# A change to a kernel

A Trainium2 kernel in raw Bass. Each change is traced through the code before it is run; then its result is given, and at the end why.

## The inputs

From the reference program:

~~~python
kernel_name = 'mk_gnn_preln_d1_gnn_r8_4a04e2'
_drawn_inputs = setup_inputs
def setup_inputs(seed: int=0):
    np.random.seed(seed)
    _w = jnp.asarray
    def _rec_inputs():
        import jax
        import jax.numpy as jnp
        _gk = jax.random.key(seed)
        x = -0.0003713 + 1 * jax.random.normal(jax.random.fold_in(_gk, 1), (12500, 128), jnp.float32)
        src = jax.random.randint(jax.random.fold_in(_gk, 2), (200000,), 0, 12500, jnp.int32)
        dst = jnp.minimum((12500 * jax.random.uniform(jax.random.fold_in(_gk, 3), (200000,)) ** 2.0).astype(jnp.int32), 99999)
        _o = jnp.argsort(dst, stable=True)
        src = src[_o]
        dst = dst[_o]
        edge_type_4 = jax.random.randint(jax.random.fold_in(_gk, 12), (200000,), 0, 4, jnp.int32)
        return (x, src, dst, edge_type_4)
    x, src, dst, edge_type_4 = _rec_inputs()
    def _L0_gnn_setup():
        import jax, jax.numpy as jnp
        import numpy as np
        N_NODES = 12500
        N_EDGES = 75000
        IN_FEATS = 128
        OUT_FEATS = 128
        N_ETYPES = 4
        key = jax.random.key(seed)
        k_x, k_ei, k_et, k_w, k_b = jax.random.split(key, 5)
        x = jax.random.normal(k_x, (N_NODES, IN_FEATS), dtype=jnp.float32)
        edge_index = jax.random.randint(k_ei, (2, N_EDGES), 0, N_NODES, dtype=jnp.int64)
        edge_types = jax.random.randint(k_et, (N_EDGES,), 0, N_ETYPES, dtype=jnp.int64)
        W = jax.random.normal(k_w, (N_ETYPES, IN_FEATS, OUT_FEATS), dtype=jnp.float32) * (1.0 / np.sqrt(IN_FEATS))
        b = jax.random.normal(k_b, (N_ETYPES, OUT_FEATS), dtype=jnp.float32) * 0.01
        return {'x': x, 'edge_index': edge_index, 'edge_types': edge_types, 'W': W, 'b': b}
    _L0_gnn_all = _L0_gnn_setup()
    _L0_gnn_in = {k: v for k, v in _L0_gnn_all.items() if k in ('W', 'b')}
    del _L0_gnn_all
    return {'x': x, 'src': src, 'dst': dst, 'edge_type_4': edge_type_4, 'L0_gnn_W': _L0_gnn_in['W'], 'L0_gnn_b': _L0_gnn_in['b']}
def setup_inputs(seed=0):
    import zlib
    import numpy as np
    out = dict(_drawn_inputs(seed))
    spreads = {}
    factors = {'L0_gnn_b': 2.754}
    for name, (base, spread) in spreads.items():
        noise = np.random.default_rng([zlib.crc32(name.encode()), seed]).standard_normal(out[name].shape)
        drawn = base * np.exp(spread * noise) if base else spread * noise
        out[name] = jnp.asarray(drawn.astype(out[name].dtype))
    for name, factor in factors.items():
        out[name] = (out[name] * factor).astype(out[name].dtype)
    return out
~~~

## The kernel

This version passes the check below. Parts that the changes do not touch are left out, as marked.

~~~python
import concourse.bass as bass
import numpy as np
from concourse import mybir
F32 = mybir.dt.float32
I32 = mybir.dt.int32
ALU = mybir.AluOpType
ACT = mybir.ActivationFunctionType
AX = mybir.AxisListType
P = 128
EPS = 1e-5
SB_TILES = 8
SLOTS = 5
BANKS = 4
LAG = 3
EARLY_SBS = 15
EARLY_ROUNDS = 2
GROUP = 14
STATS_STEPS = 7
STORE_TILES = (14, 28, 42, 56, 70, 84, 94)
Y_SLOTS = 7
def gnn_program(nc, x, src, dst, etype, w, b, out, table):
    n_nodes, d = x.shape
    n_edges = src.shape[0]
    n_types = w.shape[0]
    ydim = n_types * d
    node_tiles = -(-n_nodes // P)
    full_node_tiles = n_nodes // P
    node_tail = n_nodes - full_node_tiles * P
# ... lines 29 to 31 left out
    groups = node_tiles // GROUP
    full_chunks = full_edge_tiles // P
    tail_rows = full_edge_tiles - full_chunks * P
    chunks = 2 * groups
    sb_per_chunk = P // SB_TILES
    full_sbs = edge_tiles // SB_TILES
    last_tiles = edge_tiles - full_sbs * SB_TILES
    rounds = (full_sbs - EARLY_SBS) // SLOTS
    early_tiles = EARLY_SBS * SB_TILES
    pad_dst = node_tiles * P - 1
    type_step = 1 << pad_dst.bit_length()
    assert d == P and n_types * P == 512 and node_tiles % GROUP == 0 and GROUP % Y_SLOTS == 0 and GROUP % 2 == 0
    assert BANKS == LAG + 1 and SLOTS > LAG
    assert rounds * SLOTS + EARLY_SBS == full_sbs and last_tiles and edge_tail and node_tail
    assert full_node_tiles % GROUP == GROUP - 1 and full_chunks < chunks and early_tiles <= P and pad_dst >= n_nodes and n_types * type_step < 1 << 24
    def sb(name, shape, dt=F32):
        return nc.alloc_sbuf_tensor(name, shape, dt)
    def ps(name, shape):
        return nc.alloc_psum_tensor(name, shape, F32)
    def sem(name):
        return nc.alloc_semaphore(name)
    acc = sb("acc", [P, node_tiles, d])
    table_row = sb("table_row", [P, chunks, P], I32)
    dst_col = sb("dst_col", [P, chunks, P])
    ident = sb("ident", [P, P])
    node_iota = sb("node_iota", [P, P])
    tile_base = sb("tile_base", [P, node_tiles])
    key_iota = sb("key_iota", [P, n_types, P])
    w_sb = sb("w_sb", [d, n_types, d])
    eps = sb("eps", [P, 1])
    lists = sb("lists", [P, 3 * chunks, P], I32)
# ... lines 63 to 67 left out
    lohi_sb = sb("lohi_sb", [chunks, 2, sb_per_chunk], I32)
    ranges_by_chunk = sb("ranges_by_chunk", [chunks, sb_per_chunk, 4], I32)
    ranges = sb("ranges", [1, chunks, sb_per_chunk * 4], I32)
    order = sb("order", [1, full_sbs + 1])
    store_after = sb("store_after", [1, len(STORE_TILES)], I32)
    bias = sb("bias", [P, ydim])
    stats = sb("stats", [P, GROUP, 6])
# ... lines 75 to 86 left out
    early_x = sb("early_x", [P, early_tiles, d])
# ... lines 88 to 96 left out
    early_onehot = stage[:, key_end:key_end + SB_TILES * P].rearrange("p (t n) -> p t n", n=P)
# ... lines 98 to 100 left out
    h_sums = bias[:, :].rearrange("f (t n) -> f t n", n=P)
    edge_counts = sb("edge_counts", [P, P])
    b_rows = sb("b_rows", [P, d])
    own_messages = sb("messages", [P, SLOTS - 1, SB_TILES, d])
    own_onehot = sb("onehot", [P, SB_TILES, P])
    assert d == P and SLOTS * SB_TILES <= 3 * chunks
    shared = [lists[:, k * SB_TILES:(k + 1) * SB_TILES, :].bitcast(F32) for k in range(SLOTS)]
    messages = [own_messages[:, k, :, :] for k in range(SLOTS - 1)] + [shared[SLOTS - 1]]
    onehots = [own_onehot[:, :, :]] + shared[0:SLOTS - 1]
    ps_y = ps("ps_y", [P, 2, 512])
    ps_sum = ps("ps_sum", [P, BANKS, 512])
    ps_t = ps_sum[:, BANKS - 2:BANKS, :]
    ps_i = ps("ps_i", [P, 4, P])
    ps_node = ps("ps_node", [P, P])
    ps_key = ps_i[:, :, :].rearrange("p t n -> p (t n)")
    loaded_src0 = sem("loaded_src0")
    loaded_first = sem("loaded_first")
    loaded_edges = sem("loaded_edges")
# ... lines 119 to 123 left out
    consts = sem("consts")
    own_steps = sem("own_steps")
# ... lines 126 to 135 left out
    lohi_transposed = sem("lohi_transposed")
    ranges_made = sem("ranges_made")
    ranges_ready = sem("ranges_ready")
    stats_taken = sem("stats_taken")
    mean_var_ready = sem("mean_var_ready")
    std_ready = sem("std_ready")
    rstd_ready = sem("rstd_ready")
    norm_ready = sem("norm_ready")
    h_ready = sem("h_ready")
# ... lines 145 to 159 left out
    e_used = sem("e_used")
# ... lines 161 to 163 left out
    onehot_ready = [sem(f"onehot_ready{half}") for half in range(2)]
    first_half_done = sem("first_half_done")
    pair_done = sem("pair_done")
    pair_added = sem("pair_added")
    store_after_ready = sem("store_after_ready")
    sbs_passed = sem("sbs_passed")
    stored = sem("stored")
    flat_ranges = ranges[:, :, :].rearrange("p c s -> p (c s)")
    flat_rows = table_row[:, :, :].rearrange("p c t -> p (c t)")
    flat_dst = dst_col[:, :, :].rearrange("p c t -> p (c t)")
    flat_acc = acc[:, :, :].rearrange("p n f -> p (n f)")
# ... lines 175 to 180 left out
    max_pairs = full_sbs * node_tiles + node_tiles
    def halves(tiles):
        return (0, -(-tiles // 2)), (-(-tiles // 2), tiles)
    def wait(eng, signal, value):
        if not isinstance(value, int) or value > 0:
            eng.wait_ge(signal, value)
    def load_range(eng, s):
        regs = [eng.alloc_register(f"{eng.engine.name}_{n}_{nc.next_id()}") for n in ("lo", "hi")]
        eng.reg_load(regs, flat_ranges[0:1, bass.ds(s * 4, 2)])
        return (eng.snap(regs[0], min_val=0, max_val=node_tiles - 1),
                eng.snap(regs[1], min_val=1, max_val=node_tiles), regs)
    def counter(eng, name, start=0):
        reg = eng.alloc_register(f"{eng.engine.name}_{name}")
        eng.reg_mov(reg, start)
        return reg, lambda: eng.snap(reg, min_val=start, max_val=max_pairs + start)
    def groups_of(eng, group):
        group(0, False)
        with eng.Fori(1, groups - 1) as g:
            group(g, False)
        group(groups - 1, True)
    with nc.Block() as block:
        @block.sync
        def _(sp):
# ... lines 204 to 220 left out
            def sp_group(g, tiles):
                if tiles:
                    wait(sp, loaded_x_rest, g * 16)
                    at = (g + 2) * GROUP
                    sp.dma_start(flat_acc[:, bass.ds(at * d, tiles * d)].rearrange("p (n f) -> p n f", f=d),
                                 x[bass.ds(at * P, tiles * P), :].rearrange("(n p) f -> p n f", p=P)).then_inc(loaded_x_rest, 16)
                for i in range(GROUP):
                    n = g * GROUP + i
                    sp.wait_ge(y_ready, n + 3)
                    sp.dma_start(table[bass.ds(n * P, P), :], y[:, i % Y_SLOTS, :]).then_inc(y_stored[i % Y_SLOTS], 16)
# ... lines 231 to 234 left out
            with sp.Fori(groups - 2, groups) as g:
                sp_group(g, 0)
            sp.wait_ge(ranges_made, 1)
            sp.dma_start(ranges[:, :, :], ranges_by_chunk[:, :, :].rearrange("c s k -> c (s k)")).then_inc(ranges_ready, 16)
            sp.wait_ge(store_after_ready, 1)
            at = 0
            for n, end in enumerate(STORE_TILES):
                last_touched = sp.value_load(store_after[0:1, n:n + 1], min_val=0, max_val=full_sbs + 1)
                sp.wait_ge(sbs_passed, last_touched + LAG)
                sp.dma_start(out[at * P:end * P, :].rearrange("(n p) f -> p n f", p=P), acc[:, at:end, :]).then_inc(stored, 16)
                at = end
            sp.wait_ge(sbs_passed, full_sbs + 1 + LAG)
            sp.dma_start(out[at * P:full_node_tiles * P, :].rearrange("(n p) f -> p n f", p=P),
                         acc[:, at:full_node_tiles, :]).then_inc(stored, 16)
            sp.dma_start(out[full_node_tiles * P:n_nodes, :], acc[0:node_tail, full_node_tiles, :]).then_inc(stored, 16)
            sp.wait_ge(stored, (len(STORE_TILES) + 2) * 16)
        @block.gpsimd
        def _(pool):
# ... lines 253 to 258 left out
            pool.iota(tile_base[:, :], pattern=[[P, node_tiles]], base=0, channel_multiplier=0,
                      allow_small_or_imprecise_dtypes=True).then_inc(consts, 1)
            pool.iota(key_iota[:, :, :], pattern=[[type_step, n_types], [1, P]], base=0, channel_multiplier=0,
                      allow_small_or_imprecise_dtypes=True).then_inc(consts, 1)
            run = EARLY_ROUNDS * SLOTS
            mixed = EARLY_SBS * (run + 1)
            for part, pattern, base in ((order[:, 0:EARLY_SBS], [[run + 1, EARLY_SBS]], run + 1),
                                        (order[:, EARLY_SBS:mixed].rearrange("p (i m) -> p i m", m=run),
                                         [[run + 1, EARLY_SBS], [1, run]], 1),
                                        (order[:, mixed:full_sbs + 1], [[1, full_sbs + 1 - mixed]], mixed + 1)):
                pool.iota(part, pattern=pattern, base=base, channel_multiplier=0,
                          allow_small_or_imprecise_dtypes=True).then_inc(consts, 1)
            pool.wait_ge(early_cols, 1)
            for t in range(early_tiles):
                pool.indirect_dma_start(early_x[:, t, :], None, x,
                                        bass.IndirectOffsetOnAxis(ap=src_col[:, t:t + 1], axis=0)).then_inc(early_gathered, 16)
            for k in range(Y_SLOTS):
                pool.wait_ge(y_stored[k], 16 * node_tiles // Y_SLOTS)
# ... lines 277 to 290 left out
        def _(act):
# ... lines 292 to 335 left out
            with act.Fori(0, EARLY_SBS) as i:
# ... lines 337 to 340 left out
                for t in range(SB_TILES):
                    nc.scalar.activation(e_h[:, t, :], flat_early[:, bass.ds((i * SB_TILES + t) * d, d)], ACT.Relu,
                                         bias=e_shift[:, t:t + 1], scale=e_rstd[:, t:t + 1]).then_inc(e_h_ready, 1)
                lo, hi, regs = load_range(act, i)
                with act.Fori(lo, hi):
                    p = pair()
                    act.wait_ge(key_onehot_free, p * (SB_TILES // 2) + (SB_TILES // 2 + 2))
                    nc.scalar.copy(h_sums[:, :, :], ps_y[:, 0, :].rearrange("f (t n) -> f t n", n=P))
                    nc.scalar.copy(edge_counts[:, :], ps_y[:, 1, 0:P]).then_inc(h_sums_ready, 1)
# ... lines 350 to 353 left out
        def _(dve):
# ... lines 355 to 424 left out
                    if i in index_steps:
                        index_to_f32(g, index_steps.index(i))
            groups_of(dve, dve_group)
            dve.wait_ge(lohi_transposed, 2)
            for m, op in enumerate((ALU.min, ALU.max)):
                nc.vector.tensor_reduce(lohi_sb[:, m, :], ps_t[0:chunks, m, 0:P].rearrange("c (s t) -> c s t", t=SB_TILES),
                                        AX.X, op).then_inc(own_steps, 1)
            nc.vector.memset(ranges_by_chunk[:, :, :], 0).then_inc(own_steps, 1)
            dve.wait_ge(own_steps, 3)
            nc.vector.tensor_scalar(lohi_sb[:, :, :], lohi_sb[:, :, :], P.bit_length() - 1, None,
                                    ALU.arith_shift_right).then_inc(own_steps, 1)
            dve.wait_ge(own_steps, 4)
            nc.vector.tensor_copy(ranges_by_chunk[:, :, 0], lohi_sb[:, 0, :]).then_inc(own_steps, 1)
            dve.wait_ge(own_steps, 5)
            nc.vector.tensor_scalar_add(ranges_by_chunk[:, :, 1], lohi_sb[:, 1, :], 1.0).then_inc(ranges_made, 1)
            nc.vector.memset(type_mask[:, :, :], 0.0).then_inc(own_steps, 1)
            nc.vector.memset(ps_sum[:, :, 0:d], 0.0).then_inc(pair_added, 1)
            dve.wait_ge(early_transposed, 2)
            nc.vector.tensor_copy(type_col[:, :], ps_i[:, 0, 0:early_tiles]).then_inc(own_steps, 1)
            dve.wait_ge(own_steps, 7)
            dve.wait_ge(index_cols, groups + 1)
            dve.wait_ge(consts, 8)
            nc.vector.scalar_tensor_tensor(out=key_col[:, :], in0=type_col[:, :], scalar=float(type_step),
                                           in1=dst_col[:, 0, 0:early_tiles], op0=ALU.mult, op1=ALU.add).then_inc(own_steps, 1)
            nc.vector.tensor_copy(ps_node[:, :], node_iota[:, :]).then_inc(iotas_in_psum, 1)
            nc.vector.tensor_copy(ps_key, key_iota[:, :, :].rearrange("p t n -> p (t n)")).then_inc(iotas_in_psum, 1)
            dve.wait_ge(own_steps, 8)
            dve.wait_ge(ranges_ready, 16)
            for k in range(Y_SLOTS):
                dve.wait_ge(y_stored[k], 16 * node_tiles // Y_SLOTS)
            los = flat_ranges.rearrange("p (s k) -> p s k", k=4)[:, 0:full_sbs + 1, 0]
            for n, end in enumerate(STORE_TILES):
                nc.vector.scalar_tensor_tensor(out=last_touch[:, n, :], in0=los, scalar=float(end), in1=order[:, :],
                                               op0=ALU.is_lt, op1=ALU.mult).then_inc(own_steps, 1)
            dve.wait_ge(own_steps, 8 + len(STORE_TILES))
            nc.vector.tensor_reduce(store_after[:, :], last_touch[:, :, :], AX.X, ALU.max).then_inc(store_after_ready, 1)
            dve.wait_ge(early_gathered, 16 * early_tiles)
            dve.sem_inc(key_onehot_free, 2)
            dve.wait_ge(iotas_in_psum, 2)
            pair_reg, pair = counter(dve, "pair", 1)
            p_reg, early_count = counter(dve, "early_pair")
            needed_reg = dve.alloc_register("dve_pairs_needed")
            tile_regs = [counter(dve, f"tile_{n}_before")[0] for n in range(1, LAG + 1)]
            def add_sums(q, tile_reg, ahead=0):
                tile = dve.snap(tile_reg, min_val=0, max_val=node_tiles - 1)
                dve.wait_ge(pair_added, q + ahead)
                dve.wait_ge(pair_done, q + ahead)
                at = flat_acc[:, bass.ds(tile * d, d)]
                return nc.vector.tensor_tensor(at, at, ps_sum[:, bass.ds((q + (1 + ahead)) % BANKS, 1), 0:d], ALU.add)
            def superblock(s, home, tiles, early=False):
                lo, hi, regs = load_range(dve, s)
                dve.reg_mov(needed_reg, 1)
                with dve.Fori(lo, hi) as j:
                    q = pair()
                    needed = dve.snap(needed_reg, min_val=1, max_val=max_pairs + LAG)
                    for half, (a, z) in enumerate(halves(tiles)):
                        dve.wait_ge(pair_done if half else first_half_done, needed)
                        nc.vector.scalar_tensor_tensor(
                            out=home[:, a:z, :],
                            in0=ps_node[:, :].unsqueeze(1).broadcast_to([P, z - a, P]),
                            scalar=tile_base[:, bass.ds(j, 1)],
                            in1=flat_dst[:, bass.ds(s * SB_TILES + a, z - a)].unsqueeze(2).broadcast_to([P, z - a, P]),
                            op0=ALU.add, op1=ALU.is_equal).then_inc(onehot_ready[half], 1)
                    if early:
                        p = early_count()
                        for u in range(tiles // 2):
                            dve.wait_ge(key_onehot_free, p * (tiles // 2) + (u + 1))
                            nc.vector.scalar_tensor_tensor(
                                out=key_onehot[:, u % 2, :, :],
                                in0=ps_key.unsqueeze(1).broadcast_to([P, 2, ydim]),
                                scalar=tile_base[:, bass.ds(j, 1)],
                                in1=key_col[:, bass.ds(s * SB_TILES + 2 * u, 2)].unsqueeze(2).broadcast_to([P, 2, ydim]),
                                op0=ALU.add, op1=ALU.is_equal).then_inc(key_onehot_ready, 1)
                        dve.reg_add(p_reg, p_reg, 1)
                    add_sums(q, tile_regs[LAG - 1]).then_inc(pair_added, 1)
                    for n in range(LAG - 1, 0, -1):
                        dve.reg_mov(tile_regs[n], tile_regs[n - 1])
                    dve.reg_mov(tile_regs[0], j)
                    dve.reg_add(needed_reg, pair_reg, LAG)
                    dve.reg_add(pair_reg, pair_reg, 1)
                dve.wait_ge(pair_added, pair())
                dve.sem_inc(sbs_passed, 1)
                for r in regs:
                    dve.free_register(r)
            def early_rows(i):
                for t in range(SB_TILES):
                    nc.vector.bn_stats(e_stats[:, t, :], flat_early[:, bass.ds((i * SB_TILES + t) * d, d)]).then_inc(e_stats_taken, 1)
                dve.wait_ge(e_stats_taken, (i + 1) * SB_TILES)
                dve.wait_ge(e_used, i + 1)
                nc.vector.tensor_tensor(
                    type_mask[:, :, 0:n_types], node_iota[:, 0:n_types].unsqueeze(1).broadcast_to([P, SB_TILES, n_types]),
                    type_col[:, bass.ds(i * SB_TILES, SB_TILES)].unsqueeze(2).broadcast_to([P, SB_TILES, n_types]),
                    ALU.is_equal).then_inc(e_mask_ready, 1)
                for t in range(SB_TILES):
                    nc.vector.bn_aggr(e_mean_var[:, t, :], e_stats[:, t, :]).then_inc(e_mean_var_ready, 1)
            def early_norm(i):
                dve.wait_ge(e_std_ready, i + 1)
                nc.vector.reciprocal(e_rstd[:, :], e_std[:, :]).then_inc(e_rstd_ready, 1)
                dve.wait_ge(e_rstd_ready, i + 1)
                nc.vector.scalar_tensor_tensor(out=e_shift[:, :], in0=e_mean_var[:, :, 0], scalar=-1.0,
                                               in1=e_rstd[:, :], op0=ALU.mult, op1=ALU.mult).then_inc(e_norm_ready, 1)
            with dve.Fori(0, EARLY_SBS) as i:
                s = EARLY_SBS + i * (EARLY_ROUNDS * SLOTS)
                for m in range(EARLY_ROUNDS * SLOTS):
                    superblock(s + m, onehots[m % SLOTS], SB_TILES)
                    if m == LAG:
                        early_rows(i)
                    elif m == 2 * LAG:
                        early_norm(i)
                superblock(i, early_onehot, SB_TILES, early=True)
            with dve.Fori(EARLY_SBS * EARLY_ROUNDS, rounds) as i:
                for k in range(SLOTS):
                    superblock(EARLY_SBS + i * SLOTS + k, onehots[k], SB_TILES)
            superblock(full_sbs, onehots[0], last_tiles)
            last = pair()
            for n in range(LAG):
                add_sums(last, tile_regs[LAG - 1 - n], n).then_inc(pair_added, 1)
            dve.wait_ge(pair_added, last + LAG)
            dve.sem_inc(sbs_passed, LAG)
        @block.tensor
        def _(pe):
# ... lines 546 to 589 left out
            def pairs_done_since(signal):
                pe.wait_ge(pair_done, pe.snap(first_reg, min_val=1, max_val=max_pairs + 1) + (LAG - 1))
                pe.sem_inc(signal, 1)
            def superblock(s, k, tiles, needed, frees):
                lo, hi, regs = load_range(pe, s)
                pe.reg_mov(first_reg, pair_reg)
                with pe.Fori(lo, hi):
                    q = pair()
                    pe.wait_ge(gathered[k], needed)
                    pe.wait_ge(pair_added, q)
                    for half, (a, z) in enumerate(halves(tiles)):
                        pe.wait_ge(onehot_ready[half], q)
                        for t in range(a, z):
                            ins = nc.tensor.matmul(ps_sum[:, bass.ds(q % BANKS, 1), 0:d], onehots[k][:, t, :],
                                                   messages[k][:, t, :], start=(t == 0), stop=(t == tiles - 1))
                        ins.then_inc(pair_done if half else first_half_done, 1)
                    pe.reg_add(pair_reg, pair_reg, 1)
                if frees is not None:
                    pairs_done_since(slot_free[frees])
                for r in regs:
                    pe.free_register(r)
            def early_superblock(i):
                lo, hi, regs = load_range(pe, i)
                pe.reg_mov(first_reg, pair_reg)
                with pe.Fori(lo, hi):
                    q, p = pair(), early_count()
                    pe.wait_ge(e_mask_ready, i + 1)
                    for half, (a, z) in enumerate(halves(SB_TILES)):
                        pe.wait_ge(onehot_ready[half], q)
                        for t in range(a, z):
                            ins = nc.tensor.matmul(ps_y[:, 1, 0:P], type_mask[:, t, :], early_onehot[:, t, :],
                                                   start=(t == 0), stop=(t == SB_TILES - 1))
                        if half == 0:
                            ins.then_inc(first_half_done, 1)
                    pe.wait_ge(e_h_ready, (i + 1) * SB_TILES)
                    for u in range(SB_TILES // 2):
                        pe.wait_ge(key_onehot_ready, p * (SB_TILES // 2) + (u + 1))
                        for t in range(2):
                            ins = nc.tensor.matmul(ps_y[:, 0, :], e_h[:, 2 * u + t, :], key_onehot[:, u % 2, t, :],
                                                   start=(u == 0 and t == 0), stop=(u == SB_TILES // 2 - 1 and t == 1))
                        ins.then_inc(key_onehot_free, 1)
                    pe.wait_ge(pair_added, q)
                    pe.wait_ge(h_sums_ready, p + 1)
                    for t in range(n_types):
                        nc.tensor.matmul(ps_sum[:, bass.ds(q % BANKS, 1), 0:d], h_sums[:, t, :], w_sb[:, t, :],
                                         start=(t == 0), stop=False)
                    nc.tensor.matmul(ps_sum[:, bass.ds(q % BANKS, 1), 0:d], edge_counts[:, :], b_rows[:, :],
                                     start=False, stop=True).then_inc(pair_done, 1)
                    pe.reg_add(pair_reg, pair_reg, 1)
                    pe.reg_add(p_reg, p_reg, 1)
                pairs_done_since(slot_free[SLOTS - 1])
                pe.sem_inc(e_used, 1)
                for r in regs:
                    pe.free_register(r)
            def table_round(i, first_frees):
                for k in range(SLOTS):
                    superblock(EARLY_SBS + i * SLOTS + k, k, SB_TILES, (i + 1) * (16 * SB_TILES), k - 1 if k else first_frees)
            with pe.Fori(0, EARLY_SBS) as i:
                for m in range(EARLY_ROUNDS):
                    table_round(i * EARLY_ROUNDS + m, SLOTS - 1 if m else None)
                early_superblock(i)
            table_round(EARLY_SBS * EARLY_ROUNDS, None)
            with pe.Fori(EARLY_SBS * EARLY_ROUNDS + 1, rounds) as i:
                table_round(i, SLOTS - 1)
            superblock(full_sbs, 0, last_tiles, rounds * 16 * SB_TILES + 16 * last_tiles, None)
_INS = ["x", "src", "dst", "edge_type_4", "L0_gnn_W", "L0_gnn_b"]
def kernel(**inputs):
    import concourse.bacc as _bacc
    from concourse.bass_utils import run_bass_kernel_spmd as _run
    nc = _bacc.Bacc("TRN2", target_bir_lowering=False, num_devices=1)
    arrays, args = {}, []
    for name in _INS:
        a = np.ascontiguousarray(inputs[name])
        arrays[f"in_{name}"] = a
        args.append(nc.dram_tensor(f"in_{name}", a.shape, mybir.dt.from_np(a.dtype), kind="ExternalInput").ap())
    n_nodes, d = inputs["x"].shape
    n_types = inputs["L0_gnn_W"].shape[0]
    args.append(nc.dram_tensor("out", (n_nodes, d), F32, kind="ExternalOutput").ap())
    rows = -(-n_nodes // P) * P
    args.append(nc.dram_tensor("message_table", (rows, n_types * d), F32).ap())
    gnn_program(nc, *args)
    r = _run(nc, [arrays], core_ids=[0])
    return r.results[0]["out"]
~~~

## The check

Each version is built for the chip and then run in the instruction-level simulator with its race detector on. The run must end, and the outputs must be finite and agree with the reference within bounds. A version can fail by a data race, a semaphore race, a deadlock, NaN or inf, wrong values, a read of memory that it has not written, or a refusal by the build. The simulator fills memory that was never written with NaN and refuses most reads of bytes that still belong to an earlier tile. The race detector takes semaphore waits and drains, with what follows from them, as order. Queue order serves between TensorE's matmuls and transposes, except in the row-tile case below; on another engine it does not order a compute instruction's write after an earlier compute instruction's read, whatever the distance. It also counts as data races, when nothing orders them, two engines on one PSUM bank and 32-partition quadrant, reads included; two matmuls from different row tiles of one tiling mode into one bank and quadrant; and two Pool instructions in which different Q7 cores both read or both write the same 16 partitions, the cores being counted from each operand's start partition. A wait on an engine's compute instruction covers its earlier compute instructions. Most reads of SBUF or PSUM bytes last written under another tensor's name are refused, padding included.

## Change 1, to the kernel above

~~~diff
--- before.py
+++ after.py
@@ -18,6 +18,8 @@
 STATS_STEPS = 7
 STORE_TILES = (14, 28, 42, 56, 70, 84, 94)
 Y_SLOTS = 7
+OWN_ROUNDS = 2
+TURN = 4
 def gnn_program(nc, x, src, dst, etype, w, b, out, table):
     n_nodes, d = x.shape
     n_edges = src.shape[0]
@@ -38,6 +40,8 @@
     last_tiles = edge_tiles - full_sbs * SB_TILES
     rounds = (full_sbs - EARLY_SBS) // SLOTS
     early_tiles = EARLY_SBS * SB_TILES
+    window_rounds = rounds - OWN_ROUNDS
+    own_sbs = OWN_ROUNDS * SLOTS + 1
     pad_dst = node_tiles * P - 1
     type_step = 1 << pad_dst.bit_length()
     assert d == P and n_types * P == 512 and node_tiles % GROUP == 0 and GROUP % Y_SLOTS == 0 and GROUP % 2 == 0
@@ -50,7 +54,8 @@
         return nc.alloc_psum_tensor(name, shape, F32)
     def sem(name):
         return nc.alloc_semaphore(name)
-    acc = sb("acc", [P, node_tiles, d])
+    assert EARLY_SBS * EARLY_ROUNDS < window_rounds and node_tiles <= early_tiles and d == P
+    acc = sb("acc", [P, node_tiles + 1, d])
     table_row = sb("table_row", [P, chunks, P], I32)
     dst_col = sb("dst_col", [P, chunks, P])
     ident = sb("ident", [P, P])
@@ -68,6 +73,14 @@
     lohi_sb = sb("lohi_sb", [chunks, 2, sb_per_chunk], I32)
     ranges_by_chunk = sb("ranges_by_chunk", [chunks, sb_per_chunk, 4], I32)
     ranges = sb("ranges", [1, chunks, sb_per_chunk * 4], I32)
+    flat_lists = lists[:, :, :].rearrange("p c n -> p (c n)")
+    sbs = chunks * sb_per_chunk
+    shared_words = SLOTS * SB_TILES * P
+    all_ranges = flat_lists[:, 0:sbs * 4]
+    window_lo = flat_lists[:, shared_words:shared_words + sbs].bitcast(F32)
+    window_base = flat_lists[:, shared_words + sbs:shared_words + sbs + SLOTS + 1].bitcast(F32)
+    assert sbs * 4 <= shared_words and shared_words + sbs + SLOTS + 1 <= 3 * chunks * P
+    ranges_row = nc.dram_tensor("ranges_row", (1, sbs * 4), I32).ap()
     order = sb("order", [1, full_sbs + 1])
     store_after = sb("store_after", [1, len(STORE_TILES)], I32)
     bias = sb("bias", [P, ydim])
@@ -103,7 +116,6 @@
     b_rows = sb("b_rows", [P, d])
     own_messages = sb("messages", [P, SLOTS - 1, SB_TILES, d])
     own_onehot = sb("onehot", [P, SB_TILES, P])
-    assert d == P and SLOTS * SB_TILES <= 3 * chunks
     shared = [lists[:, k * SB_TILES:(k + 1) * SB_TILES, :].bitcast(F32) for k in range(SLOTS)]
     messages = [own_messages[:, k, :, :] for k in range(SLOTS - 1)] + [shared[SLOTS - 1]]
     onehots = [own_onehot[:, :, :]] + shared[0:SLOTS - 1]
@@ -112,6 +124,7 @@
     ps_t = ps_sum[:, BANKS - 2:BANKS, :]
     ps_i = ps("ps_i", [P, 4, P])
     ps_node = ps("ps_node", [P, P])
+    x_rows = early_x[:, 0:node_tiles, :]
     ps_key = ps_i[:, :, :].rearrange("p t n -> p (t n)")
     loaded_src0 = sem("loaded_src0")
     loaded_first = sem("loaded_first")
@@ -136,6 +149,16 @@
     lohi_transposed = sem("lohi_transposed")
     ranges_made = sem("ranges_made")
     ranges_ready = sem("ranges_ready")
+    ranges_written = sem("ranges_written")
+    ranges_everywhere = sem("ranges_everywhere")
+    windows_ready = sem("windows_ready")
+    base_made = sem("base_made")
+    acc_cleared = sem("acc_cleared")
+    last_window_added = sem("last_window_added")
+    windows_summed = sem("windows_summed")
+    x_reloaded = sem("x_reloaded")
+    tiles_turned = sem("tiles_turned")
+    tiles_made = sem("tiles_made")
     stats_taken = sem("stats_taken")
     mean_var_ready = sem("mean_var_ready")
     std_ready = sem("std_ready")
@@ -189,6 +212,10 @@
         eng.reg_load(regs, flat_ranges[0:1, bass.ds(s * 4, 2)])
         return (eng.snap(regs[0], min_val=0, max_val=node_tiles - 1),
                 eng.snap(regs[1], min_val=1, max_val=node_tiles), regs)
+    def load_windows(eng, s):
+        regs = [eng.alloc_register(f"{eng.engine.name}_{n}_{nc.next_id()}") for n in ("first", "windows")]
+        eng.reg_load(regs, flat_ranges[0:1, bass.ds(s * 4 + 2, 2)])
+        return regs[0], eng.snap(regs[1], min_val=1, max_val=node_tiles), regs
     def counter(eng, name, start=0):
         reg = eng.alloc_register(f"{eng.engine.name}_{name}")
         eng.reg_mov(reg, start)
@@ -236,14 +263,24 @@
                 sp_group(g, 0)
             sp.wait_ge(ranges_made, 1)
             sp.dma_start(ranges[:, :, :], ranges_by_chunk[:, :, :].rearrange("c s k -> c (s k)")).then_inc(ranges_ready, 16)
+            sp.dma_start(ranges_row.rearrange("a (c m) -> (a c) m", c=chunks), ranges_by_chunk[:, :, :].rearrange("c s k -> c (s k)")
+                         ).then_inc(ranges_written, 16)
+            sp.wait_ge(ranges_written, 16)
+            sp.dma_start(all_ranges, ranges_row.broadcast_to([P, sbs * 4])).then_inc(ranges_everywhere, 16)
+            sp.wait_ge(e_used, EARLY_SBS + 1)
+            for at in range(0, node_tiles, GROUP):
+                tiles = min(GROUP, full_node_tiles - at)
+                sp.dma_start(x_rows[:, at:at + tiles, :], x[at * P:(at + tiles) * P, :].rearrange("(n p) f -> p n f", p=P)
+                             ).then_inc(x_reloaded, 16)
+            sp.dma_start(x_rows[0:node_tail, full_node_tiles, :], x[full_node_tiles * P:n_nodes, :]).then_inc(x_reloaded, 16)
             sp.wait_ge(store_after_ready, 1)
             at = 0
             for n, end in enumerate(STORE_TILES):
-                last_touched = sp.value_load(store_after[0:1, n:n + 1], min_val=0, max_val=full_sbs + 1)
-                sp.wait_ge(sbs_passed, last_touched + LAG)
+                last_touched = sp.value_load(store_after[0:1, n:n + 1], min_val=0, max_val=own_sbs)
+                sp.wait_ge(sbs_passed, last_touched + (1 + LAG))
                 sp.dma_start(out[at * P:end * P, :].rearrange("(n p) f -> p n f", p=P), acc[:, at:end, :]).then_inc(stored, 16)
                 at = end
-            sp.wait_ge(sbs_passed, full_sbs + 1 + LAG)
+            sp.wait_ge(sbs_passed, own_sbs + 1 + LAG)
             sp.dma_start(out[at * P:full_node_tiles * P, :].rearrange("(n p) f -> p n f", p=P),
                          acc[:, at:full_node_tiles, :]).then_inc(stored, 16)
             sp.dma_start(out[full_node_tiles * P:n_nodes, :], acc[0:node_tail, full_node_tiles, :]).then_inc(stored, 16)
@@ -260,14 +297,10 @@
                       allow_small_or_imprecise_dtypes=True).then_inc(consts, 1)
             pool.iota(key_iota[:, :, :], pattern=[[type_step, n_types], [1, P]], base=0, channel_multiplier=0,
                       allow_small_or_imprecise_dtypes=True).then_inc(consts, 1)
-            run = EARLY_ROUNDS * SLOTS
-            mixed = EARLY_SBS * (run + 1)
-            for part, pattern, base in ((order[:, 0:EARLY_SBS], [[run + 1, EARLY_SBS]], run + 1),
-                                        (order[:, EARLY_SBS:mixed].rearrange("p (i m) -> p i m", m=run),
-                                         [[run + 1, EARLY_SBS], [1, run]], 1),
-                                        (order[:, mixed:full_sbs + 1], [[1, full_sbs + 1 - mixed]], mixed + 1)):
-                pool.iota(part, pattern=pattern, base=base, channel_multiplier=0,
-                          allow_small_or_imprecise_dtypes=True).then_inc(consts, 1)
+            first_own = full_sbs + 1 - own_sbs
+            pool.memset(order[:, 0:first_own], 0.0).then_inc(consts, 1)
+            pool.iota(order[:, first_own:full_sbs + 1], pattern=[[1, own_sbs]], base=1, channel_multiplier=0,
+                      allow_small_or_imprecise_dtypes=True).then_inc(consts, 1)
             pool.wait_ge(early_cols, 1)
             for t in range(early_tiles):
                 pool.indirect_dma_start(early_x[:, t, :], None, x,
@@ -341,8 +374,8 @@
                 for t in range(SB_TILES):
                     nc.scalar.activation(e_h[:, t, :], flat_early[:, bass.ds((i * SB_TILES + t) * d, d)], ACT.Relu,
                                          bias=e_shift[:, t:t + 1], scale=e_rstd[:, t:t + 1]).then_inc(e_h_ready, 1)
-                lo, hi, regs = load_range(act, i)
-                with act.Fori(lo, hi):
+                first, windows, regs = load_windows(act, i)
+                with act.Fori(0, windows):
                     p = pair()
                     act.wait_ge(key_onehot_free, p * (SB_TILES // 2) + (SB_TILES // 2 + 2))
                     nc.scalar.copy(h_sums[:, :, :], ps_y[:, 0, :].rearrange("f (t n) -> f t n", n=P))
@@ -425,30 +458,38 @@
                     if i in index_steps:
                         index_to_f32(g, index_steps.index(i))
             groups_of(dve, dve_group)
+            dve.wait_ge(h_ready, node_tiles)
+            nc.vector.memset(acc[:, :, :], 0.0).then_inc(acc_cleared, 1)
             dve.wait_ge(lohi_transposed, 2)
             for m, op in enumerate((ALU.min, ALU.max)):
                 nc.vector.tensor_reduce(lohi_sb[:, m, :], ps_t[0:chunks, m, 0:P].rearrange("c (s t) -> c s t", t=SB_TILES),
                                         AX.X, op).then_inc(own_steps, 1)
             nc.vector.memset(ranges_by_chunk[:, :, :], 0).then_inc(own_steps, 1)
             dve.wait_ge(own_steps, 3)
+            nc.vector.tensor_copy(ranges_by_chunk[:, :, 2], lohi_sb[:, 0, :]).then_inc(own_steps, 1)
+            nc.vector.tensor_tensor(ranges_by_chunk[:, :, 3], lohi_sb[:, 1, :], lohi_sb[:, 0, :], ALU.subtract).then_inc(own_steps, 1)
+            dve.wait_ge(own_steps, 5)
             nc.vector.tensor_scalar(lohi_sb[:, :, :], lohi_sb[:, :, :], P.bit_length() - 1, None,
                                     ALU.arith_shift_right).then_inc(own_steps, 1)
-            dve.wait_ge(own_steps, 4)
+            nc.vector.tensor_scalar(ranges_by_chunk[:, :, 3], ranges_by_chunk[:, :, 3], P.bit_length() - 1, None,
+                                    ALU.arith_shift_right).then_inc(own_steps, 1)
+            dve.wait_ge(own_steps, 7)
             nc.vector.tensor_copy(ranges_by_chunk[:, :, 0], lohi_sb[:, 0, :]).then_inc(own_steps, 1)
-            dve.wait_ge(own_steps, 5)
-            nc.vector.tensor_scalar_add(ranges_by_chunk[:, :, 1], lohi_sb[:, 1, :], 1.0).then_inc(ranges_made, 1)
+            nc.vector.tensor_scalar_add(ranges_by_chunk[:, :, 1], lohi_sb[:, 1, :], 1.0).then_inc(own_steps, 1)
+            dve.wait_ge(own_steps, 9)
+            nc.vector.tensor_scalar_add(ranges_by_chunk[:, :, 3], ranges_by_chunk[:, :, 3], 1.0).then_inc(ranges_made, 1)
             nc.vector.memset(type_mask[:, :, :], 0.0).then_inc(own_steps, 1)
             nc.vector.memset(ps_sum[:, :, 0:d], 0.0).then_inc(pair_added, 1)
             dve.wait_ge(early_transposed, 2)
             nc.vector.tensor_copy(type_col[:, :], ps_i[:, 0, 0:early_tiles]).then_inc(own_steps, 1)
-            dve.wait_ge(own_steps, 7)
+            dve.wait_ge(own_steps, 11)
             dve.wait_ge(index_cols, groups + 1)
-            dve.wait_ge(consts, 8)
+            dve.wait_ge(consts, 7)
             nc.vector.scalar_tensor_tensor(out=key_col[:, :], in0=type_col[:, :], scalar=float(type_step),
                                            in1=dst_col[:, 0, 0:early_tiles], op0=ALU.mult, op1=ALU.add).then_inc(own_steps, 1)
             nc.vector.tensor_copy(ps_node[:, :], node_iota[:, :]).then_inc(iotas_in_psum, 1)
             nc.vector.tensor_copy(ps_key, key_iota[:, :, :].rearrange("p t n -> p (t n)")).then_inc(iotas_in_psum, 1)
-            dve.wait_ge(own_steps, 8)
+            dve.wait_ge(own_steps, 12)
             dve.wait_ge(ranges_ready, 16)
             for k in range(Y_SLOTS):
                 dve.wait_ge(y_stored[k], 16 * node_tiles // Y_SLOTS)
@@ -456,35 +497,53 @@
             for n, end in enumerate(STORE_TILES):
                 nc.vector.scalar_tensor_tensor(out=last_touch[:, n, :], in0=los, scalar=float(end), in1=order[:, :],
                                                op0=ALU.is_lt, op1=ALU.mult).then_inc(own_steps, 1)
-            dve.wait_ge(own_steps, 8 + len(STORE_TILES))
+            dve.wait_ge(own_steps, 12 + len(STORE_TILES))
             nc.vector.tensor_reduce(store_after[:, :], last_touch[:, :, :], AX.X, ALU.max).then_inc(store_after_ready, 1)
+            dve.wait_ge(ranges_everywhere, 16)
+            nc.vector.tensor_copy(window_lo, all_ranges.rearrange("p (s k) -> p s k", k=4)[:, :, 2]).then_inc(windows_ready, 1)
             dve.wait_ge(early_gathered, 16 * early_tiles)
             dve.sem_inc(key_onehot_free, 2)
+            dve.wait_ge(windows_ready, 1)
+            dve.wait_ge(acc_cleared, 1)
             dve.wait_ge(iotas_in_psum, 2)
             pair_reg, pair = counter(dve, "pair", 1)
             p_reg, early_count = counter(dve, "early_pair")
             needed_reg = dve.alloc_register("dve_pairs_needed")
-            tile_regs = [counter(dve, f"tile_{n}_before")[0] for n in range(1, LAG + 1)]
-            def add_sums(q, tile_reg, ahead=0):
-                tile = dve.snap(tile_reg, min_val=0, max_val=node_tiles - 1)
+            column_reg, _ = counter(dve, "column")
+            column_regs = [counter(dve, f"column_{n}_before")[0] for n in range(1, LAG + 1)]
+            def add_sums(q, before, ahead=0):
+                column = dve.snap(before, min_val=0, max_val=node_tiles * P - 1)
                 dve.wait_ge(pair_added, q + ahead)
                 dve.wait_ge(pair_done, q + ahead)
-                at = flat_acc[:, bass.ds(tile * d, d)]
+                at = flat_acc[:, bass.ds(column, P)]
                 return nc.vector.tensor_tensor(at, at, ps_sum[:, bass.ds((q + (1 + ahead)) % BANKS, 1), 0:d], ALU.add)
-            def superblock(s, home, tiles, early=False):
-                lo, hi, regs = load_range(dve, s)
+            def make_onehot(s, home, tiles, base):
+                needed = dve.snap(needed_reg, min_val=1, max_val=max_pairs + LAG)
+                for half, (a, z) in enumerate(halves(tiles)):
+                    dve.wait_ge(pair_done if half else first_half_done, needed)
+                    nc.vector.scalar_tensor_tensor(
+                        out=home[:, a:z, :],
+                        in0=ps_node[:, :].unsqueeze(1).broadcast_to([P, z - a, P]),
+                        scalar=base,
+                        in1=flat_dst[:, bass.ds(s * SB_TILES + a, z - a)].unsqueeze(2).broadcast_to([P, z - a, P]),
+                        op0=ALU.add, op1=ALU.is_equal).then_inc(onehot_ready[half], 1)
+            def next_pair(q):
+                add_sums(q, column_regs[LAG - 1]).then_inc(pair_added, 1)
+                for n in range(LAG - 1, 0, -1):
+                    dve.reg_mov(column_regs[n], column_regs[n - 1])
+                dve.reg_mov(column_regs[0], column_reg)
+                dve.reg_add(needed_reg, pair_reg, LAG)
+                dve.reg_add(pair_reg, pair_reg, 1)
+            def superblock(s, home, base_at, tiles, early=False):
+                first, windows, regs = load_windows(dve, s)
+                dve.reg_mov(column_reg, first)
                 dve.reg_mov(needed_reg, 1)
-                with dve.Fori(lo, hi) as j:
+                with dve.Fori(0, windows) as j:
                     q = pair()
-                    needed = dve.snap(needed_reg, min_val=1, max_val=max_pairs + LAG)
-                    for half, (a, z) in enumerate(halves(tiles)):
-                        dve.wait_ge(pair_done if half else first_half_done, needed)
-                        nc.vector.scalar_tensor_tensor(
-                            out=home[:, a:z, :],
-                            in0=ps_node[:, :].unsqueeze(1).broadcast_to([P, z - a, P]),
-                            scalar=tile_base[:, bass.ds(j, 1)],
-                            in1=flat_dst[:, bass.ds(s * SB_TILES + a, z - a)].unsqueeze(2).broadcast_to([P, z - a, P]),
-                            op0=ALU.add, op1=ALU.is_equal).then_inc(onehot_ready[half], 1)
+                    base = window_base[:, base_at:base_at + 1]
+                    nc.vector.tensor_tensor(base, window_lo[:, bass.ds(s, 1)], tile_base[:, bass.ds(j, 1)], ALU.add).then_inc(base_made, 1)
+                    dve.wait_ge(base_made, q)
+                    make_onehot(s, home, tiles, base)
                     if early:
                         p = early_count()
                         for u in range(tiles // 2):
@@ -492,20 +551,46 @@
                             nc.vector.scalar_tensor_tensor(
                                 out=key_onehot[:, u % 2, :, :],
                                 in0=ps_key.unsqueeze(1).broadcast_to([P, 2, ydim]),
-                                scalar=tile_base[:, bass.ds(j, 1)],
+                                scalar=base,
                                 in1=key_col[:, bass.ds(s * SB_TILES + 2 * u, 2)].unsqueeze(2).broadcast_to([P, 2, ydim]),
                                 op0=ALU.add, op1=ALU.is_equal).then_inc(key_onehot_ready, 1)
                         dve.reg_add(p_reg, p_reg, 1)
-                    add_sums(q, tile_regs[LAG - 1]).then_inc(pair_added, 1)
-                    for n in range(LAG - 1, 0, -1):
-                        dve.reg_mov(tile_regs[n], tile_regs[n - 1])
-                    dve.reg_mov(tile_regs[0], j)
-                    dve.reg_add(needed_reg, pair_reg, LAG)
-                    dve.reg_add(pair_reg, pair_reg, 1)
+                    next_pair(q)
+                    dve.reg_add(column_reg, column_reg, P)
+                for r in regs:
+                    dve.free_register(r)
+            def own_superblock(s, home, tiles):
+                lo, hi, regs = load_range(dve, s)
+                dve.reg_mov(needed_reg, 1)
+                with dve.Fori(lo, hi) as j:
+                    q = pair()
+                    make_onehot(s, home, tiles, tile_base[:, bass.ds(j, 1)])
+                    dve.reg_mul(column_reg, j, P)
+                    next_pair(q)
                 dve.wait_ge(pair_added, pair())
                 dve.sem_inc(sbs_passed, 1)
                 for r in regs:
                     dve.free_register(r)
+            def finish_windows():
+                last = pair()
+                for n in range(LAG):
+                    dve.wait_ge(pair_done, last + n)
+                    column = dve.snap(column_regs[LAG - 1 - n], min_val=0, max_val=node_tiles * P - 1)
+                    wait(dve, last_window_added, n)
+                    at = flat_acc[:, bass.ds(column, P)]
+                    nc.vector.tensor_tensor(at, at, ps_sum[:, bass.ds((last + (1 + n)) % BANKS, 1), 0:d], ALU.add).then_inc(last_window_added, 1)
+                dve.wait_ge(pair_added, last)
+                dve.wait_ge(last_window_added, LAG)
+                nc.vector.memset(ps_sum[:, :, 0:d], 0.0).then_inc(windows_summed, 1)
+                dve.wait_ge(x_reloaded, (groups + 1) * 16)
+                for c, at in enumerate(range(0, node_tiles, TURN)):
+                    end = min(at + TURN, node_tiles)
+                    dve.wait_ge(tiles_turned, end)
+                    nc.vector.tensor_tensor(acc[:, at:end, :], x_rows[:, at:end, :],
+                                            ps_y[:, c % 2, 0:(end - at) * P].rearrange("p (n f) -> p n f", f=d), ALU.add).then_inc(tiles_made, 1)
+                dve.wait_ge(windows_summed, 1)
+                dve.wait_ge(tiles_made, -(-node_tiles // TURN))
+                dve.sem_inc(sbs_passed, 1)
             def early_rows(i):
                 for t in range(SB_TILES):
                     nc.vector.bn_stats(e_stats[:, t, :], flat_early[:, bass.ds((i * SB_TILES + t) * d, d)]).then_inc(e_stats_taken, 1)
@@ -526,19 +611,23 @@
             with dve.Fori(0, EARLY_SBS) as i:
                 s = EARLY_SBS + i * (EARLY_ROUNDS * SLOTS)
                 for m in range(EARLY_ROUNDS * SLOTS):
-                    superblock(s + m, onehots[m % SLOTS], SB_TILES)
+                    superblock(s + m, onehots[m % SLOTS], m % SLOTS, SB_TILES)
                     if m == LAG:
                         early_rows(i)
                     elif m == 2 * LAG:
                         early_norm(i)
-                superblock(i, early_onehot, SB_TILES, early=True)
-            with dve.Fori(EARLY_SBS * EARLY_ROUNDS, rounds) as i:
+                superblock(i, early_onehot, SLOTS, SB_TILES, early=True)
+            with dve.Fori(EARLY_SBS * EARLY_ROUNDS, window_rounds) as i:
                 for k in range(SLOTS):
-                    superblock(EARLY_SBS + i * SLOTS + k, onehots[k], SB_TILES)
-            superblock(full_sbs, onehots[0], last_tiles)
+                    superblock(EARLY_SBS + i * SLOTS + k, onehots[k], k, SB_TILES)
+            finish_windows()
+            with dve.Fori(window_rounds, rounds) as i:
+                for k in range(SLOTS):
+                    own_superblock(EARLY_SBS + i * SLOTS + k, onehots[k], SB_TILES)
+            own_superblock(full_sbs, onehots[0], last_tiles)
             last = pair()
             for n in range(LAG):
-                add_sums(last, tile_regs[LAG - 1 - n], n).then_inc(pair_added, 1)
+                add_sums(last, column_regs[LAG - 1 - n], n).then_inc(pair_added, 1)
             dve.wait_ge(pair_added, last + LAG)
             dve.sem_inc(sbs_passed, LAG)
         @block.tensor
@@ -590,8 +679,12 @@
             def pairs_done_since(signal):
                 pe.wait_ge(pair_done, pe.snap(first_reg, min_val=1, max_val=max_pairs + 1) + (LAG - 1))
                 pe.sem_inc(signal, 1)
-            def superblock(s, k, tiles, needed, frees):
-                lo, hi, regs = load_range(pe, s)
+            def superblock(s, k, tiles, needed, frees, own):
+                if own:
+                    lo, hi, regs = load_range(pe, s)
+                else:
+                    first, hi, regs = load_windows(pe, s)
+                    lo = 0
                 pe.reg_mov(first_reg, pair_reg)
                 with pe.Fori(lo, hi):
                     q = pair()
@@ -600,8 +693,11 @@
                     for half, (a, z) in enumerate(halves(tiles)):
                         pe.wait_ge(onehot_ready[half], q)
                         for t in range(a, z):
-                            ins = nc.tensor.matmul(ps_sum[:, bass.ds(q % BANKS, 1), 0:d], onehots[k][:, t, :],
-                                                   messages[k][:, t, :], start=(t == 0), stop=(t == tiles - 1))
+                            still, moves = messages[k][:, t, :], onehots[k][:, t, :]
+                            if own:
+                                still, moves = moves, still
+                            ins = nc.tensor.matmul(ps_sum[:, bass.ds(q % BANKS, 1), 0:d], still, moves,
+                                                   start=(t == 0), stop=(t == tiles - 1))
                         ins.then_inc(pair_done if half else first_half_done, 1)
                     pe.reg_add(pair_reg, pair_reg, 1)
                 if frees is not None:
@@ -609,9 +705,9 @@
                 for r in regs:
                     pe.free_register(r)
             def early_superblock(i):
-                lo, hi, regs = load_range(pe, i)
+                first, windows, regs = load_windows(pe, i)
                 pe.reg_mov(first_reg, pair_reg)
-                with pe.Fori(lo, hi):
+                with pe.Fori(0, windows):
                     q, p = pair(), early_count()
                     pe.wait_ge(e_mask_ready, i + 1)
                     for half, (a, z) in enumerate(halves(SB_TILES)):
@@ -631,9 +727,9 @@
                     pe.wait_ge(pair_added, q)
                     pe.wait_ge(h_sums_ready, p + 1)
                     for t in range(n_types):
-                        nc.tensor.matmul(ps_sum[:, bass.ds(q % BANKS, 1), 0:d], h_sums[:, t, :], w_sb[:, t, :],
+                        nc.tensor.matmul(ps_sum[:, bass.ds(q % BANKS, 1), 0:d], w_sb[:, t, :], h_sums[:, t, :],
                                          start=(t == 0), stop=False)
-                    nc.tensor.matmul(ps_sum[:, bass.ds(q % BANKS, 1), 0:d], edge_counts[:, :], b_rows[:, :],
+                    nc.tensor.matmul(ps_sum[:, bass.ds(q % BANKS, 1), 0:d], b_rows[:, :], edge_counts[:, :],
                                      start=False, stop=True).then_inc(pair_done, 1)
                     pe.reg_add(pair_reg, pair_reg, 1)
                     pe.reg_add(p_reg, p_reg, 1)
@@ -641,17 +737,26 @@
                 pe.sem_inc(e_used, 1)
                 for r in regs:
                     pe.free_register(r)
-            def table_round(i, first_frees):
+            def table_round(i, first_frees, own=False):
                 for k in range(SLOTS):
-                    superblock(EARLY_SBS + i * SLOTS + k, k, SB_TILES, (i + 1) * (16 * SB_TILES), k - 1 if k else first_frees)
+                    superblock(EARLY_SBS + i * SLOTS + k, k, SB_TILES, (i + 1) * (16 * SB_TILES), k - 1 if k else first_frees, own)
+            def turn_tiles():
+                pe.wait_ge(windows_summed, 1)
+                for n in range(node_tiles):
+                    wait(pe, tiles_made, n // TURN - 1)
+                    nc.tensor.transpose(ps_y[:, n // TURN % 2, n % TURN * P:(n % TURN + 1) * P], acc[:, n, :], ident[:, :]
+                                        ).then_inc(tiles_turned, 1)
             with pe.Fori(0, EARLY_SBS) as i:
                 for m in range(EARLY_ROUNDS):
                     table_round(i * EARLY_ROUNDS + m, SLOTS - 1 if m else None)
                 early_superblock(i)
             table_round(EARLY_SBS * EARLY_ROUNDS, None)
-            with pe.Fori(EARLY_SBS * EARLY_ROUNDS + 1, rounds) as i:
+            with pe.Fori(EARLY_SBS * EARLY_ROUNDS + 1, window_rounds) as i:
                 table_round(i, SLOTS - 1)
-            superblock(full_sbs, 0, last_tiles, rounds * 16 * SB_TILES + 16 * last_tiles, None)
+            turn_tiles()
+            with pe.Fori(window_rounds, rounds) as i:
+                table_round(i, SLOTS - 1, True)
+            superblock(full_sbs, 0, last_tiles, rounds * 16 * SB_TILES + 16 * last_tiles, None, True)
 _INS = ["x", "src", "dst", "edge_type_4", "L0_gnn_W", "L0_gnn_b"]
 def kernel(**inputs):
     import concourse.bacc as _bacc
~~~

### Trace

1. The diff, in order.
 - Constants: `OWN_ROUNDS`, `TURN`, `window_rounds`, `own_sbs`. `acc` grows by one tile (512 bytes a partition).
 - Views in `lists`: `all_ranges`, `window_lo`, `window_base`. `ranges_row` in DRAM; `x_rows` over `early_x`; ten semaphores; `load_windows`.
 - SP: `ranges_by_chunk` goes to DRAM and back broadcast, `x` is reloaded after `e_used`, and store waits become `own_sbs` counts.
 - Pool: `order` becomes a memset and one iota.
 - ACT: early loop over windows.
 - DVE: `acc` memset, range columns 2 and 3, new `own_steps` totals, `superblock` by windows, `own_superblock`, `finish_windows`.
 - PE: swapped operands, `turn_tiles`, the `own` flag.

2. Sizes. 200000 edges make 1563 tiles, so `full_sbs` = 195, `last_tiles` = 3, `rounds` = 36, `window_rounds` = 34, `own_sbs` = 11, and first own superblock 15 + 34·5 = 185. `first_own` = 196 - 11 = 185, which agrees. `node_tiles` = 98, `chunks` = 14, `sbs` = 224.

3. `own_steps` and `consts`. Two reduces and a memset give 3; copy and subtract 5; two shifts 7; copy and add 9; `type_mask` 10; `type_col` 11; `key_col` 12. The waits 3, 5, 7, 9, 11, 12 match. The order fill now has two increments in place of three, so `consts` 8 becomes 7. Closed by the counts.

4. `lists` reuse. `all_ranges` takes words 0 to 895, inside `onehots[1]`; `window_lo` and `window_base` start at word 5120, beyond the 5120 shared words. Can a onehot overwrite `all_ranges` before it is read? `dve.wait_ge(windows_ready, 1)` follows the copy and precedes every superblock. Some earlier readers of `lists` lie in left-out helpers and are not guessed at.

5. `x_rows` reload. `early_rows(0)` already waits `e_used` for 1, so fifteen more increments give 16 = `EARLY_SBS + 1`. At the sixteenth, PE has waited `e_h_ready` for all activations that read `early_x`, and those follow the `bn_stats`. DMAs: seven groups and a tail, 128 = `(groups + 1) * 16`. Rows 84 to 127 of tile 97 keep gathered values, finite and not stored. Does SP block anything while waiting? `ranges_everywhere` is issued before it. No deadlock there.

6. Window bounds. A column reaches at most 12543, and 12543 + 128 = 12671, inside 99·128 = 12672. In bounds.

7. The pair pipeline in the loop. `add_sums(q)` reads bank (q + 1) % 4, pair q - 3's bank, after `pair_done` ≥ q. It also waits `pair_added` ≥ q, which is the completion of the previous add, then increments to q + 1. The accumulation into `acc` is therefore chained through `pair_added`. The old superblock ended with `dve.wait_ge(pair_added, pair())`; the window version has no such wait, only `own_superblock` keeps it.

8. `finish_windows`, first trip. `last = pair()`, the latest add in program order is `add_sums(last - 1)`, which raises `pair_added` to `last`. For n = 0 the code is `dve.wait_ge(pair_done, last + n)`, then `wait(dve, last_window_added, n)`, which issues nothing for 0. Then the `tensor_tensor` reads and writes `flat_acc[:, bass.ds(column, P)]`. The wait `dve.wait_ge(pair_added, last)` stands after the loop. Does anything order the n = 0 add behind `add_sums(last - 1)`?

9. Candidates. `pair_done` ≥ `last` comes from PE's pair `last - 3`, which waited only for `pair_added` ≥ `last - 3`. Even pair `last - 1` waits for `last - 1`, one short. PE's pair `last` is behind `turn_tiles`, which waits for `windows_summed`, issued later. `add_sums(last - 1)` itself waited for `last - 1`, so only that final add stays open. No later DVE instruction is waited on before n = 0. The Trainium skill's VectorE page says that the drain between operations does not make a same-engine read after write safe, and the check says queue order does not order a write after an earlier read either.

10. Do the two adds share bytes? With one window per superblock they are pairs of superblocks 181 and 182. With dst = 12500·u² and u near 0.927, 1024 edges span about 25000·0.927·1024/200000 = 119 nodes, with a deviation near 4. Windows are 128 columns wide and begin at each superblock's lowest dst, so neighbouring windows overlap by about 9 columns. The overlapping columns of `acc` are read and written by both adds with nothing between. A data race. For n = 1 and 2, `last_window_added` is waited on and the chain holds.

11. A second place: `window_base`. Each pair writes `window_base[:, base_at]` and `make_onehot` reads it as scalar. Across superblocks, `base_at` repeats five superblocks later, and the `pair_added` waits between cover the earlier reads. Within one superblock of two windows the next write reuses the same column. Between the onehots of pair q and the base write of q + 1 stands `add_sums(q)`, whose `pair_added` ≥ q covers only the add before those onehots. The write after read is unordered there. It needs a span of 128 or more, which a mean of 119 makes possible but not sure in the late superblocks.

12. The bank handover. `finish_windows` adds banks (last + 1), (last + 2) and (last + 3), then clears all four after `last_window_added` ≥ 3. PE's pair `last` waits behind `windows_summed`. The first three own pairs then add zeros at old columns, which is harmless. Closed by `pe.wait_ge(windows_summed, 1)`.

13. The turn. Chunk c uses bank c % 2 and PE waits `tiles_made` ≥ c - 1, which is chunk c - 2 evacuated. DVE writes `acc` tiles only after `tiles_turned` reaches their end. ACT's earlier reads of `ps_y` are covered by `h_sums_ready`. Closed.

14. Stores. `sbs_passed` gets 1 + 11 + 3 = 15 = `own_sbs + 1 + LAG`. A last touch of 0 waits for 4: the finish and three own superblocks, each at least one pair, so the zero adds are past. Closed.

15. Swapped operands. Window pairs use messages as stationary and onehots as moving, giving [feature, node] sums, which fit `flat_acc` columns; early pairs swap likewise. The transposes restore [node, feature]. Values agree.

16. Weighing. The missing order before the first add of `finish_windows` (steps 8 to 10) is met on any schedule, given the nearly certain column overlap; the `window_base` reuse is possible as well and of the same kind. The forecast is that the detector reports a data race on `acc` between two VectorE adds.

Verdict before the run: it fails with a data race (chance of passing: 8 in 100).

### Result

The version failed with a data race.

~~~text
RaceCondition: Single-core race (core 0)
READ(acc) without proper synchronization with prior op WRITE(acc) which is DVE instruction #1456, but this READ is only synchronized with DVE instructions through #1453.
Prior Instruction I-7972 : DVE TensorTensor out=[dt.float32@acc_set:R[DVE_tmp_7975][[12672, 128], [1, 128]]] in=[dt.float32@acc_set:R[DVE_tmp_7975][[12672, 128], [1, 128]], dt.float32@ps_sum_set:R[DVE_tmp_7985][[2048, 128], [1, 128]]] op=AluOpType.add  update:S[pair_added]++1
Current Instruction I-8002 : DVE TensorTensor out=[dt.float32@acc_set:R[DVE_tmp_8005][[12672, 128], [1, 128]]] in=[dt.float32@acc_set:R[DVE_tmp_8005][[12672, 128], [1, 128]], dt.float32@ps_sum_set:R[DVE_tmp_8015][[2048, 128], [1, 128]]] op=AluOpType.add  update:S[last_window_added]++1
~~~

## Trying a fix

Steps 8 to 10 found it: I-7972, DVE #1456, is the loop's final add; I-8002 is the n = 0 add. Its order reaches only #1453, likely the last `base_made` increment. The wait must precede the loop. Step 11's `window_base` rewrite needs `pair_added` likewise.

~~~diff
--- before.py
+++ after.py
@@ -541,4 +541,5 @@
                 with dve.Fori(0, windows) as j:
                     q = pair()
+                    dve.wait_ge(pair_added, q)
                     base = window_base[:, base_at:base_at + 1]
                     nc.vector.tensor_tensor(base, window_lo[:, bass.ds(s, 1)], tile_base[:, bass.ds(j, 1)], ALU.add).then_inc(base_made, 1)
@@ -574,4 +575,5 @@
             def finish_windows():
                 last = pair()
+                dve.wait_ge(pair_added, last)
                 for n in range(LAG):
                     dve.wait_ge(pair_done, last + n)
@@ -580,5 +582,4 @@
                     at = flat_acc[:, bass.ds(column, P)]
                     nc.vector.tensor_tensor(at, at, ps_sum[:, bass.ds((last + (1 + n)) % BANKS, 1), 0:d], ALU.add).then_inc(last_window_added, 1)
-                dve.wait_ge(pair_added, last)
                 dve.wait_ge(last_window_added, LAG)
                 nc.vector.memset(ps_sum[:, :, 0:d], 0.0).then_inc(windows_summed, 1)
~~~

The memset and adds 1 to `last - 1` bring `pair_added` to `last`, so the moved wait covers the final loop add. At pair q the new wait covers add q - 1 and hence every earlier reader of `base`; the memset satisfies q = 1. Both waits count increments already issued, so no deadlock arises. What remains is the unrun code after this point, such as the turn, the reload and the stores, whose counts agree. Chance of passing: 82 in 100.

The patched version passed the check.

The run confirms the wait before the first tail add; the patched version was not run on a chip. The patch cures the fault. "The wait must precede the loop" is too strong: inside it, before the add, would serve too. "Unrun" is too strong for the reload: SP issues it once `e_used` reaches 16, which PE brings about before the pair that the n = 0 add waits for, so it can have begun before the failing add. The first hunk, tested by no run alone, orders step 11's rewrite in two-window superblocks. In one-window superblocks it adds order not needed.

## Why change 1 failed

A VectorE read-modify-write needs a semaphore wait or a drain that orders it after an earlier one on the same bytes. The check asks for that, and the Trainium skill's VectorE page says that the drain does not make such a read safe and reports the tail of a just-written tile read stale. Before the change the last adds went through `add_sums`, with its `pair_added` wait inside. The shared columns are such a tail, so a chip could read them stale (not run).

The trace in hindsight. The forecast was right, and steps 8 to 10 decided it.

False, step 4: "`window_lo` and `window_base` start at word 5120". Only `window_lo` does; `window_base` starts at 5120 + 224 = 5344. Step 11's "`base_at` repeats five superblocks later" is loose: it is six when an early superblock lies between, and eleven for the early column; its conclusion holds.

The runs settle step 9 but not step 11: the failing run reported nothing in the window loop before the tail, which fits superblocks of one window each, though no output shows their spans. Step 9 leans partly on left-out lines, such as the starting value of `pair_done`.

To carry over. When a drain tail is rewritten outside the helper that made a chained read-modify-write safe, check that its first trip waits for the last update of the loop before, especially where a guard of zero issues nothing and neighbouring windows overlap.
